# A change to a kernel

A Trainium2 kernel in raw Bass. Each change is traced through the code before it is run; then its result is given, and at the end why.

## The inputs

From the reference program:

~~~python
kernel_name = 'mk_decoder_preln_d2_seqx_r4_22b0cf'
~~~

The reference program's inputs, by name, type and shape:

~~~text
x: float32 [4, 1024, 256]
ctx_1024: float32 [4, 154, 256]
L0_attn_qkv_w: float32 [256, 768]
L0_attn_qkv_b: float32 [768]
L0_attn_w1_write: float32 [256, 64]
L0_attn_w2_write: float32 [256, 64]
L0_attn_w1_read: float32 [256, 64]
L0_attn_w2_read: float32 [256, 64]
L0_attn_kv_geo_w: float32 [256, 512]
L0_attn_out_w: float32 [256, 256]
L0_attn_out_b: float32 [256]
L0_attn_kv_gate: float32 []
L0_attn_mem_scale: float32 [16]
L0_attn_decay_logits: float32 [16]
L0_xattn_Wq: float32 [256, 256]
L0_xattn_bq: float32 [256]
L0_xattn_Wk: float32 [256, 256]
L0_xattn_bk: float32 [256]
L0_xattn_Wv: float32 [256, 256]
L0_xattn_bv: float32 [256]
L0_xattn_Wo: float32 [256, 256]
L0_xattn_bo: float32 [256]
L0_ffn_w1: float32 [1024, 256]
L0_ffn_conv_w: float32 [1024, 1, 3]
L0_ffn_conv_b: float32 [1024]
L0_ffn_w2: float32 [256, 1024]
L1_attn_w_in: float32 [768, 256]
L1_attn_b_in: float32 [768]
L1_attn_w_out: float32 [256, 256]
L1_attn_b_out: float32 [256]
L1_xattn_Wq: float32 [256, 256]
L1_xattn_bq: float32 [256]
L1_xattn_Wk: float32 [256, 256]
L1_xattn_bk: float32 [256]
L1_xattn_Wv: float32 [256, 256]
L1_xattn_bv: float32 [256]
L1_ffn_router_w: float32 [16, 256]
L1_ffn_router_bias: float32 [16]
L1_ffn_up_proj: float32 [16, 256, 128]
L1_ffn_gate_proj: float32 [16, 256, 128]
L1_ffn_down_proj: float32 [16, 128, 256]
L1_ffn_sh_gate: float32 [256, 256]
L1_ffn_sh_up: float32 [256, 256]
L1_ffn_sh_down: float32 [256, 256]
~~~

## The kernel

This version passes the check below. Parts that the changes do not touch are left out, as marked.

~~~python
import math
from contextlib import ExitStack
import numpy as np
import concourse.bass as bass
import concourse.mybir as mybir
F32 = mybir.dt.float32
BF16 = mybir.dt.bfloat16
U32 = mybir.dt.uint32
F32R = mybir.dt.float32r
ALU = mybir.AluOpType
ACT = mybir.ActivationFunctionType
AX = mybir.AxisListType
P = 128
B, T, D, S = 4, 1024, 256, 154
NT = T // P
# ... lines 16 to 21 left out
HALF = 512
# ... lines 23 to 31 left out
HID = 1024
NH = HID // P
# ... lines 34 to 38 left out
ROUND = 12582912.0
# ... lines 40 to 50 left out
    def up(self, name, *key, by=1):
        self.count[name] = self.count.get(name, 0) + by
        self.values[(self.trip, name, *key)] = self.count[name]
        return self.sem(name), by
    def at(self, name, *key):
        return self.sem(name), self.values.get((self.trip, name, *key), 1)
# ... lines 57 to 62 left out
        self.engine, self.met = engine, {}
    def wait_ge(self, sem, value):
        if self.met.get(sem.name, 0) < value:
            self.met[sem.name] = value
            self.engine.wait_ge(sem, value)
class Area:
    def __init__(self, whole, words):
        self.whole, self.words, self.at = whole, words, 0
# ... lines 71 to 88 left out
def widen(ap, n):
    shape = list(ap.shape)
    shape[-1] = n
    return ap.broadcast_to(shape)
# ... lines 93 to 120 left out
def attention_plan(keys, causal, lead, extra, beside, together):
# ... lines 122 to 139 left out
    def add(*pieces):
# ... lines 141 to 184 left out
def build_program(nc, io, known):
    ctx = ExitStack()
    with ctx:
        out_stored = ctx.enter_context(nc.semaphore("out_stored"))
        m = Marks(nc, ctx, known)
        up, at, at_before, at_setup = m.up, m.at, m.at_before, m.at_setup
        sb = lambda name, *shape, dtype=F32: ctx.enter_context(nc.sbuf_tensor(name, [P, *shape], dtype))
        queues = pe, act, dve, pool, sp = [Queue(e) for e in (nc.tensor, nc.scalar, nc.vector, nc.gpsimd, nc.sync)]
        psum = ctx.enter_context(nc.psum_tensor("psum", [P, 8, HALF], F32))
        bank = lambda k: psum[:, k, :]
        banks = lambda k, n: psum[:, k:k + n, :]
        flat_banks = lambda k, n: banks(k, n).rearrange("p a b -> p (a b)")
# ... lines 197 to 200 left out
        ident = resident["ident"]
# ... lines 202 to 207 left out
        rounders = sb("rounders", 3)
# ... lines 209 to 233 left out
        def own(ins, *event):
            name, *key = event or ("dve_step",)
            ins.then_inc(*up(name, *key))
            dve.wait_ge(m.sem(name), m.count[name])
        def pool_own(ins, *event):
            name, *key = event or ("pool_step",)
            ins.then_inc(*up(name, *key))
            pool.wait_ge(m.sem(name), m.count[name])
# ... lines 242 to 244 left out
        setup.at = (STACK + 2) * KD * HALF
        tri = setup.take(2 * P)
        both = ((w1f, w1q), (w2f, w2q))
        FIRST = ("ident", "geo", "qkv", "in_qb", "in_kb", "kv_geo", "pair_spread", "kv_gate", "mem_scale_rows", "head_logits", "logit_rows",
                 "in_vb", "out0", "out0_b")
        def setup_sync():
            load_next(0, "first")
            nc.sync.dma_start(resident["ident"][:, :], io["r_ident"]).then_inc(*up("first_constants_loaded", by=16))
# ... lines 253 to 273 left out
        FOLDED = (("in_vb", "out0", "out0_b"), ("cross_vb", "cross_o", "cross_ob"), ("second_vb", "out1", "out1_b"))
        def fold_tensor(j, place):
            bias, w, _ = FOLDED[j]
# ... lines 277 to 279 left out
        def fold_vector(j, place):
            out = resident[FOLDED[j][2]]
            dve.wait_ge(*at("biases_folded", j))
            nc.vector.tensor_tensor(out[:, :], out[:, :], bank(place)[:, 0:D], ALU.add).then_inc(*up("biases_added", j))
# ... lines 284 to 339 left out
        def norm_half(tag, i0, rows=None):
            norm_variance(tag, i0, HT)
            norm_root(tag, i0, HT)
            if by_scalar(tag, i0):
                nc.vector.scalar_tensor_tensor(out=root_parts(i0, HT)[1], in0=mean_of(i0, HT), scalar=-1.0, in1=rstd[:, i0:i0 + HT],
                                               op0=ALU.mult, op1=ALU.mult).then_inc(*up("vector_norm", "scaled", tag))
# ... lines 346 to 363 left out
        def norm_rows(tag, j, rows=None):
            if tag in SUMMED:
                dve.wait_ge(*at("added", tag, j // 2))
            nc.vector.tensor_scalar(xn[:, j, :], (x if rows is None else rows)[:, j, :], mv[:, 2 * j:2 * j + 1], rstd[:, j:j + 1],
                                    ALU.subtract, ALU.mult).then_inc(*up("vector_norm", "normed", tag, j))
        def root_scalar(tag, half, n=HT):
# ... lines 370 to 388 left out
        def turn_scalar(tag, j):
            act.wait_ge(*at("rows_turned", tag, j))
            dst = xT[:, :, 1 + 2 * P * j:1 + 2 * P * (j + 1)].rearrange("p k (a c) -> p a k c", a=2)
            nc.scalar.copy(dst, turn_bank(tag, j).rearrange("p (a k c) -> p a k c", a=2, k=KD)).then_inc(*up("turned", tag, j))
# ... lines 393 to 413 left out
        area.at = words - (NT + 2) * VW
# ... lines 415 to 419 left out
        area.at = STACK * KD * HALF
# ... lines 421 to 426 left out
        area.at = PAIRS_AT
        q_more_pairs = area.take(CROSS_SLOTS, 2, T, dtype=BF16)
        area.at = PAIRS_AT
# ... lines 430 to 433 left out
        lines_area.at = PAIRS_AT
        L, N = (lines_area.take(2 * NT, 6, H) for _ in range(2))
        lines_area.at = PAIRS_AT + 3 * T + 2 * NT * PAIRS * H
        n2, s0, s1, rn = (lines_area.take(2 * NT * H) for _ in range(4))
        lines_area.at = area.at - 2 * NT * 6 * H
        LN = lines_area.take(2 * NT, 6, H)
        area.at = PAIRS_AT + 2 * SLOTS * T
        key_gate = area.take(KD, T)
        area.at = W1_AT
        w1_wide = area.take(KD, HID)
        area.at = 0
        hq = area.take(NH, T, dtype=BF16)
        absolute, hi = area.take(2, T), area.take(T)
        area.at = PAIRS_AT
        conv = area.take(NH, T)
        area.at = 0
# ... lines 450 to 453 left out
        area.at = WIDE_AT
# ... lines 455 to 496 left out
        def heads_tensor(A, entered, wait):
            a, ring = A.tag, A.ring()
            if entered:
                entered(pe)
                busy_tensor(wait, 7)
# ... lines 502 to 615 left out
        def heads_scalar(A):
            a, ring = A.tag, A.ring()
            nc.scalar.activation(small[:, 420:421], ident[:, 0:1], ACT.Exp)
            for kind, *key in A.plan:
# ... lines 620 to 627 left out
                elif kind == "gather":
# ... lines 629 to 632 left out
                    nc.scalar.copy(kept, bank(7)).then_inc(*up("gathered", a, pair))
                elif kind == "top":
# ... lines 635 to 638 left out
                    nc.scalar.copy(top_rows[0:PARTS * TH, pair % 2, :], bank(ring[(kind, *key)][0]).bitcast(BF16)[0:PARTS * TH, 0:P]).then_inc(*up("top_turned", a, pair))
                elif kind == "turn":
                    k, half = key
                    act.wait_ge(*at("out_spun", a, *key))
                    nc.scalar.copy(oT[:, k, HALF * half:HALF * (half + 1)], bank(ring[(kind, *key)][0])).then_inc(*up("out_turned", a, *key))
# ... lines 644 to 651 left out
        def heads_vector(A):
            a, ring = A.tag, A.ring()
            own(nc.vector.memset(tops, -3e38))
            for kind, *key in A.plan:
# ... lines 656 to 673 left out
                elif kind == "norm":
# ... lines 675 to 682 left out
                    nc.vector.tensor_tensor(out, src[:, :, :, 0:DH], spread(over, 3, DH), ALU.mult).then_inc(*up("normalised", a, pair))
# ... lines 684 to 696 left out
        def heads_gpsimd(A, bias=None):
            a = A.tag
            for kind, *key in A.plan:
# ... lines 700 to 705 left out
                elif kind == "cut":
# ... lines 707 to 715 left out
                    nc.gpsimd.tensor_tensor(column(2), top_rest, column(1), ALU.subtract).then_inc(*up("top_cut", a, pair))
# ... lines 717 to 841 left out
        def sum_scalar(tag, j):
            act.wait_ge(*at("vector_norm", "counted", tag, j))
            nc.scalar.copy(x[:, 2 * j:2 * j + 2, :].rearrange("p i d -> p (i d)"), bank(j)).then_inc(*up("added", tag, j))
        def out_gpsimd(A, bias, rows=None):
            nc.gpsimd.tensor_tensor(x[:, :, :], x[:, :, :] if rows is None else rows, spread(bias, 1, NT), ALU.add).then_inc(*up("filled", A.tag))
# ... lines 847 to 916 left out
        def products_tensor(q):
            pe.wait_ge(*at("products", PRODUCTS_OF[q]))
            for n in (2 * q, 2 * q + 1):
# ... lines 920 to 922 left out
                for i in range(NT):
                    ins = nc.tensor.transpose(dst[0:CR, P * i:P * (i + 1)],
                                              prods.rearrange("p a s h -> p a (s h)")[:, 2 * i + n % 2, q * CR:(q + 1) * CR], ident[:, :])
                ins.then_inc(*up("products_turned", n))
        def memory_tensor(q):
# ... lines 928 to 931 left out
            for n in range(4):
                k, half = divmod(n, 2)
                ins = nc.tensor.matmul(bank(n), resident["pair_spread"][0:CR, q, P * k:P * (k + 1)],
                                       turned_read[0:CR, q, HALF * half:HALF * (half + 1)], start=(q == 0), stop=(q == 2), skip_group_check=True)
# ... lines 936 to 938 left out
        def gated_scalar():
            for j in range(NT // 2):
                act.wait_ge(*at("points", j))
                nc.scalar.copy(lines[:, 2 * j:2 * j + 2, :].rearrange("p a c -> p (a c)"), bank(4 + j)).then_inc(*up("points_copied", j))
            for n, (name, k, half) in enumerate(in_units):
# ... lines 944 to 947 left out
                if name == "geo":
                    ins = nc.scalar.copy(raw_half(k_geo, k, half), bank(n % 4))
                else:
                    dst, bias = {"q": (q_raw, "in_qb"), "k": (k_raw, "in_kb")}[name]
                    ins = nc.scalar.activation(raw_half(dst, k, half), bank(n % 4), ACT.Identity, bias=resident[bias][:, k:k + 1])
# ... lines 953 to 957 left out
            for k in range(KD):
                act.wait_ge(*at("unit_copied", in_units.index(("q", k, 1))))
                nc.scalar.copy(in_halves(Q_HIGH, k), q_raw[:, :, k]).then_inc(*up("queries_high", k))
            for k in range(KD):
                act.wait_ge(*at("queries_rest", k))
                nc.scalar.copy(in_halves(Q_MIDDLE, k), q_raw[:, :, k]).then_inc(*up("queries_middle", k))
# ... lines 964 to 976 left out
        def values_scalar(i0, i1):
            for i in range(i0, i1):
                act.wait_ge(*at("values_projected", i))
                nc.scalar.copy(V_heads[:, i], bank(value_banks[i])[:, 0:D].rearrange("p (h d) -> p h d", d=DH))
                nc.scalar.copy(v_geo[:, i, :], bank(value_banks[i])[:, D:2 * D]).then_inc(*up("values_copied", i))
        def products_scalar(q):
            for n in (2 * q, 2 * q + 1):
# ... lines 984 to 986 left out
                nc.scalar.copy((turned_write, turned_read)[n % 2][0:CR, q, :], flat_banks(4 + 2 * (n % 2), 2)[0:CR, :]).then_inc(*up("products_copied", n))
# ... lines 988 to 991 left out
        def keys_high(n):
            k, half = divmod(n, 2)
            act.wait_ge(*at("keys_full", n))
            nc.scalar.copy(half_of(k_cut[:, K_HIGH], k, half), raw_half(k_raw, k, half)).then_inc(*up("keys_high", n))
        def keys_middle(n):
            k, half = divmod(n, 2)
            act.wait_ge(*at("keys_rest", n))
            nc.scalar.copy(half_of(k_cut[:, K_MIDDLE], k, half), raw_half(k_raw, k, half)).then_inc(*up("keys_middle", n))
        def in_halves(j, k):
            return q_cut[:, j, k].rearrange("p (half t) -> p half t", half=2)
        def cut_whole(high, middle, low, whole):
            pool_own(nc.gpsimd.tensor_copy(high, whole))
            pool_own(nc.gpsimd.tensor_tensor(whole, whole, high, ALU.subtract))
            pool_own(nc.gpsimd.tensor_copy(middle, whole))
            return nc.gpsimd.tensor_tensor(low, whole, middle, ALU.subtract)
# ... lines 1007 to 1020 left out
        def gate_values(n):
            two, by_head = slice(2 * n, 2 * n + 2), lambda v: v.rearrange("p i (h d) -> p i h d", d=DH)
            pool.wait_ge(*at("gate_ready"))
            pool_own(nc.gpsimd.tensor_tensor(by_head(v_geo)[:, two], by_head(v_geo)[:, two], spread(gate[:, two, :], 3, DH), ALU.mult))
            nc.gpsimd.tensor_tensor(V_heads[:, two], V_heads[:, two], by_head(v_geo)[:, two], ALU.add).then_inc(*up("values_ready_own", n))
            if n == 3:
                pool.wait_ge(*at("values_ready_own", n))
        def gated_vector():
# ... lines 1029 to 1031 left out
            for i, (k0, n) in enumerate(((0, 3), (3, 2), (5, 1))):
                nc.vector.tensor_tensor(L[:, :, k0:k0 + n, :], spread(one[:, :, i, :], 2, n), two[:, :, i + 1:4, :], ALU.mult)
                ins = nc.vector.tensor_tensor(N[:, :, k0:k0 + n, :], one[:, :, i + 1:4, :], spread(two[:, :, i, :], 2, n), ALU.mult)
# ... lines 1035 to 1038 left out
            own(nc.vector.tensor_tensor(flat(L), flat(L), flat(N), ALU.subtract))
            own(nc.vector.tensor_tensor(flat(N), flat(L), flat(L), ALU.mult))
            nc.vector.tensor_reduce(n2.rearrange("p (a h) -> p a h", h=H), N.rearrange("p a k h -> p a h k"), AX.X, ALU.add) \
# ... lines 1042 to 1048 left out
            own(nc.vector.tensor_tensor(s1, s1, n2, ALU.mult))
            own(nc.vector.tensor_tensor(s0, s0, s1, ALU.add))
            own(nc.vector.tensor_scalar(s0, s0, 0.5, 1e-12, ALU.mult, ALU.max))
# ... lines 1052 to 1054 left out
            for k in range(6):
                nc.vector.tensor_tensor(by(LN, 0)[:, :, k, :], by(L, 0)[:, :, 5 - k, :], rnv[:, :, 0, :], ALU.mult)
                ins = nc.vector.scalar_tensor_tensor(out=by(LN, 1)[:, :, k, :], in0=by(L, 1)[:, :, k, :], scalar=J_SIGN[k],
                                                     in1=rnv[:, :, 1, :], op0=ALU.mult, op1=ALU.mult)
# ... lines 1059 to 1068 left out
            for k in range(KD):
                dve.wait_ge(*at("queries_high", k))
                nc.vector.tensor_tensor(q_raw[:, :, k], q_raw[:, :, k], in_halves(Q_HIGH, k), ALU.subtract).then_inc(*up("queries_rest", k))
# ... lines 1072 to 1080 left out
        def queries_low(k):
            dve.wait_ge(*at("queries_middle", k))
            own(nc.vector.tensor_tensor(in_halves(Q_LOW, k), q_raw[:, :, k], in_halves(Q_MIDDLE, k), ALU.subtract), "queries_cut", k)
        def gate_vector():
            dve.wait_ge(*at("gates_turned"))
            nc.vector.tensor_scalar(gate[:, :, :], gate_bank, resident["kv_gate"][:, 0:1], None, ALU.mult).then_inc(*up("gate_ready"))
        def lines_product(p):
            s, n = sum(6 - before for before in range(p)), 6 - p
            nc.vector.tensor_tensor(prods[:, :, s:s + n, :], spread(LN[:, :, p, :], 2, n), LN[:, :, p:6, :], ALU.mult).then_inc(*up("products", p))
        def scan_lines(q):
            dve.wait_ge(*at("products_copied", 2 * q))
            nc.vector.tensor_tensor_scan(turned_write[0:CR, q, :], widen(decay[0:CR, :], T), turned_write[0:CR, q, :],
                                         0.0, ALU.mult, ALU.add).then_inc(*up("scanned", q))
        def read_lines(q):
# ... lines 1095 to 1098 left out
            nc.vector.tensor_tensor(read[:, 1:T], read[:, 1:T], turned_write[0:CR, q, 0:T - 1], ALU.mult).then_inc(*up("read_lines", q))
        def keys_full(n):
# ... lines 1101 to 1103 left out
            own(nc.vector.scalar_tensor_tensor(out=geo, in0=part, scalar=resident["kv_gate"][:, 0:1], in1=geo, op0=ALU.mult, op1=ALU.mult))
            nc.vector.tensor_tensor(raw, raw, geo, ALU.add).then_inc(*up("keys_full", n))
        def keys_rest(n):
# ... lines 1107 to 1109 left out
            nc.vector.tensor_tensor(raw, raw, half_of(k_cut[:, K_HIGH], k, half), ALU.subtract).then_inc(*up("keys_rest", n))
        def keys_low(n):
            k, half = divmod(n, 2)
            dve.wait_ge(*at("keys_middle", n))
            nc.vector.tensor_tensor(half_of(k_cut[:, K_LOW], k, half), raw_half(k_raw, k, half), half_of(k_cut[:, K_MIDDLE], k, half), ALU.subtract) \
# ... lines 1115 to 1138 left out
        def context_scalar(n, src):
            act.wait_ge(*at("context_projected", n))
            if n == KD:
                for i, size in enumerate(CTX):
                    ins = nc.scalar.copy(V_ctx_heads[0:size, i], src[0:size, D * i:D * (i + 1)].rearrange("p (h d) -> p h d", d=DH))
            else:
                for j, bias in enumerate(("cross_kb", "cross_kb_swapped")):
                    ins = nc.scalar.activation(k_turn[:, n, j], src[:, S * j:S * (j + 1)], ACT.Identity, bias=resident[bias][:, n:n + 1])
            ins.then_inc(*up("context_copied", "own", n))
        def context_gpsimd(n):
            pool.wait_ge(*at("context_copied", "own", n))
            if n < KD:
                nc.gpsimd.tensor_tensor(k_turn[:, n, 0], k_turn[:, n, 0], resident["cos"][:, 0:S], ALU.mult)
                pool_own(nc.gpsimd.tensor_tensor(k_turn[:, n, 1], k_turn[:, n, 1], resident["sin"][:, 0:S], ALU.mult))
                pool_own(nc.gpsimd.tensor_tensor(k_turn[:, n, 0], k_turn[:, n, 0], k_turn[:, n, 1], ALU.add))
                pool_own(cut_whole(ctx_cut[:, K_HIGH, n], ctx_cut[:, K_MIDDLE, n], ctx_cut[:, K_LOW, n], k_turn[:, n, 0]))
# ... lines 1155 to 1168 left out
        def cross_scalar():
            for n, (k, half) in enumerate(cross_units):
                act.wait_ge(*at("cross_rotated", n))
                nc.scalar.copy(half_of(q_cut[:, Q_HIGH], k, half), raw_half(q_raw, k, half)).then_inc(*up("cross_high", n))
# ... lines 1173 to 1176 left out
        def cross_middle(n):
            k, half = cross_units[n]
            act.wait_ge(*at("cross_rest", n))
            nc.scalar.copy(half_of(q_cut[:, Q_MIDDLE], k, half), raw_half(q_raw, k, half)).then_inc(*up("cross_middle", n))
            act.wait_ge(*at("cross_middle", n))
            nc.scalar.copy(half_of(q_cut[:, Q_MIDDLE_TOO], k, half), half_of(q_cut[:, Q_MIDDLE], k, half)).then_inc(*up("cross_middle", "again", n))
        def cross_vector():
            for n, (k, half) in enumerate(cross_units):
                dve.wait_ge(*at("cross_projected", n))
                for j, (bias, wave) in enumerate((("cross_qb", "cos"), ("cross_qb_swapped", "sin"))):
                    ins = nc.vector.scalar_tensor_tensor(out=rot[:, j, :], in0=bank(cross_banks[n] + j), scalar=resident[bias][:, k:k + 1],
                                                         in1=resident[wave][:, HALF * half:HALF * (half + 1)], op0=ALU.add, op1=ALU.mult)
                own(ins)
                own(nc.vector.tensor_tensor(raw_half(q_raw, k, half), rot[:, 0, :], rot[:, 1, :], ALU.add), "cross_rotated", n)
# ... lines 1191 to 1195 left out
        def cross_rest(n):
# ... lines 1197 to 1199 left out
            nc.vector.tensor_tensor(raw, raw, half_of(q_cut[:, Q_HIGH], k, half), ALU.subtract).then_inc(*up("cross_rest", n))
        def cross_gpsimd():
            for n, (k, half) in enumerate(cross_units):
                pool.wait_ge(*at("cross_middle", n))
                nc.gpsimd.tensor_tensor(half_of(q_cut[:, Q_LOW], k, half), raw_half(q_raw, k, half), half_of(q_cut[:, Q_MIDDLE], k, half), ALU.subtract) \
                    .then_inc(*up("cross_cut", n))
        def cross_queries(k, low=True):
            if low:
                sp.wait_ge(*at("cross_cut", 2 + k))
                sp.wait_ge(*at("cross_middle", "again", 2 + k))
# ... lines 1210 to 1213 left out
        q_top, q_inv, q_scale, q_last = (small[:, 400 + NT * j:400 + NT * (j + 1)] for j in range(4))
        hidden_banks = lambda mm: flat_banks(2 * (mm % 3), 2)
        fed = lambda i: bank(2 + i // 2)[:, D * (i % 2):D * (i % 2 + 1)]
        def quantiser(w_inverse, *event):
            own(nc.vector.reciprocal(q_scale, q_top))
            own(nc.vector.tensor_scalar(q_scale, q_scale, 127.0, None, ALU.mult), *event)
            own(nc.vector.tensor_scalar(q_inv, q_top, 1.0 / 127.0, w_inverse, ALU.mult, ALU.mult))
        def busy_tensor(n, place=6):
            for _ in range(n):
                nc.tensor.matmul(bank(place).rearrange("p (a c) -> p a c", c=P), ident_bf[:, :], spread(ident_bf[:, :], 1, 4), start=True, stop=True, skip_group_check=True)
        def feed_tensor():
            busy_tensor(27)
            pe.wait_ge(*at("numbers_scaled"))
            busy_tensor(7)
# ... lines 1228 to 1230 left out
            for mm in range(NH):
# ... lines 1232 to 1236 left out
            pe.wait_ge(*at("convolved", NH - 2))
            busy_tensor(20)
            pe.wait_ge(*at("activated", NH - 1))
            for i in range(NT):
                ins = nc.tensor.transpose(flat_banks(4, 2)[:, P * i:P * (i + 1)], conv[:, NH - 1, P * i:P * (i + 1)], ident[:, :])
            ins.then_inc(*up("tops_turned", 0))
            pe.wait_ge(*at("raised", NH - 2))
            for i in range(NT):
                ins = nc.tensor.transpose(flat_banks(0, 2)[:, P * i:P * (i + 1)], hi[:, P * i:P * (i + 1)], ident[:, :])
            ins.then_inc(*up("tops_turned", 1))
            busy_tensor(8)
            pe.wait_ge(*at("hidden_scale"))
            for i in range(NT):
                ins = nc.tensor.matmul(flat_banks(6, 2)[:, P * i:P * (i + 1)], widen(q_scale[:, i:i + 1], P), ident[:, :], start=True, stop=True)
# ... lines 1251 to 1274 stand in the diff
                turn_scalar("quantised", j)
            for mm in range(NH + 1):
                if mm < NH:
                    act.wait_ge(*at("hidden_projected", mm))
                    nc.scalar.activation(conv[:, mm, :], hidden_banks(mm), ACT.Identity, bias=resident["conv_b"][:, mm:mm + 1],
                                         scale=resident["conv_w"][:, mm, 1:2]).then_inc(*up("middle", mm))
                if mm:
                    act.wait_ge(*at("convolved", mm - 1))
                    nc.scalar.activation(conv[:, mm - 1, :], conv[:, mm - 1, :], ACT.Silu).then_inc(*up("activated", mm - 1))
                if 0 < mm < NH:
                    act.wait_ge(*at("activated", mm - 1))
# ... lines 1286 to 1296 stand in the diff
            turn_scalar("feed", 0)
            turn_scalar("feed", 1)
            root_scalar("feed", 1)
            second_high(0)
            turn_scalar("feed", 2)
            turn_scalar("feed", 3)
        def feed_vector():
            dve.wait_ge(*normed("cross", HT - 1))
            dve.wait_ge(*normed("cross", NT - 1))
            own(nc.vector.tensor_reduce(q_top, xn[:, :, :], AX.X, ALU.max, apply_absolute_value=True))
            own(nc.vector.tensor_scalar(q_top, q_top, 1e-5, None, ALU.max))
            quantiser(wscale[:, 0:1], "numbers_scaled")
            for i in range(NT):
                ins = nc.vector.tensor_scalar(xn[:, i, :], xn[:, i, :], q_scale[:, i:i + 1], ROUND, ALU.mult, ALU.add)
            own(ins)
            for i in range(NT):
                nc.vector.tensor_scalar(xn[:, i, :], xn[:, i, :], ROUND, q_inv[:, i:i + 1], ALU.subtract, ALU.mult).then_inc(*up("vector_norm", "normed", "quantised", i))
            w = resident["conv_w"]
            for mm in range(NH + 1):
                if mm < NH:
                    c, h = conv[:, mm, :], hidden_banks(mm)
                    dve.wait_ge(*at("middle", mm))
                    own(nc.vector.scalar_tensor_tensor(out=c[:, 1:T], in0=h[:, 0:T - 1], scalar=w[:, mm, 0:1], in1=c[:, 1:T],
                                                       op0=ALU.mult, op1=ALU.add))
                    nc.vector.scalar_tensor_tensor(out=c[:, 0:T - 1], in0=h[:, 1:T], scalar=w[:, mm, 2:3], in1=c[:, 0:T - 1],
                                                   op0=ALU.mult, op1=ALU.add).then_inc(*up("convolved", mm))
                if mm >= 3:
                    dve.wait_ge(*at("absolute", mm - 2))
                    if mm > 3:
                        dve.wait_ge(*at("raised", mm - 3))
                    nc.vector.tensor_tensor(hi, hi, absolute[:, (mm - 2) % 2], ALU.max).then_inc(*up("raised", mm - 2))
            dve.wait_ge(*at("tops_turned", 0))
            own(nc.vector.tensor_reduce(q_top, flat_banks(4, 2).rearrange("p (i b) -> p i b", i=NT), AX.X, ALU.max, apply_absolute_value=True))
            dve.wait_ge(*at("tops_turned", 1))
            own(nc.vector.tensor_reduce(q_last, flat_banks(0, 2).rearrange("p (i b) -> p i b", i=NT), AX.X, ALU.max))
# ... lines 1332 to 1344 stand in the diff
                                                   op0=ALU.mult, op1=ALU.add))
                norm_vector("feed", i)
        second_units = [(name, k, half) for k in range(KD) for half in range(2) for name in ("k", "q")]
        second_parts = {"q": (slice(0, D), "second_qb", q_cut, q_raw, (Q_HIGH, Q_MIDDLE, Q_LOW)),
                        "k": (slice(D, 2 * D), "second_kb", k_cut, k_raw, (K_HIGH, K_MIDDLE, K_LOW))}
        def second_unit_tensor(n):
            name, k, half = second_units[n]
            if n < 4:
                pe.wait_ge(*at("turned", "feed", 3 if n else 1))
            project_turned(bank(n), resident["qkv1"][:, :, second_parts[name][0]], k, "feed", half).then_inc(*up("second_projected", n))
        def second_tensor():
            for n in range(1, len(second_units)):
                second_unit_tensor(n)
            pe.wait_ge(*at("second_rest", 0))
            busy_tensor(2, 0)
# ... lines 1360 to 1365 left out
        def second_values_scalar(i):
            act.wait_ge(*at("second_values", i))
            nc.scalar.copy(V_heads[:, i], bank(i % 4)[:, 0:D].rearrange("p (h d) -> p h d", d=DH)).then_inc(*up("values_ready_second", i))
# ... lines 1369 to 1376 left out
        def second_high(n):
            name, k, half = second_units[n]
            _, bias, cut, _, parts = second_parts[name]
            act.wait_ge(*at("second_projected", n))
            nc.scalar.activation(half_of(cut[:, parts[0]], k, half), bank(n), ACT.Identity, bias=resident[bias][:, k:k + 1]).then_inc(*up("second_high", n))
        def second_middle(n):
# ... lines 1383 to 1385 left out
            nc.scalar.copy(half_of(cut[:, parts[1]], k, half), raw_half(rest, k, half)).then_inc(*up("second_middle", n))
# ... lines 1387 to 1396 left out
        def second_rest(n):
            name, k, half = second_units[n]
            _, bias, cut, rest, parts = second_parts[name]
            dve.wait_ge(*at("second_high", n))
            nc.vector.scalar_tensor_tensor(out=raw_half(rest, k, half), in0=bank(n), scalar=resident[bias][:, k:k + 1],
                                           in1=half_of(cut[:, parts[0]], k, half), op0=ALU.add, op1=ALU.subtract).then_inc(*up("second_rest", n))
        def first_cut(n):
# ... lines 1404 to 1406 left out
            nc.vector.tensor_tensor(half_of(cut[:, parts[2]], k, half), raw_half(rest, k, half), half_of(cut[:, parts[1]], k, half), ALU.subtract) \
                .then_inc(*up("second_rest", "cut", n))
        def second_gpsimd():
            pool.wait_ge(*at("vector_norm", "normed", "feed", NT - 1))
            for n, (name, k, half) in enumerate(second_units):
                _, _, cut, rest, parts = second_parts[name]
                if n >= 4:
                    pool.wait_ge(*at("second_rest", "cut", 3))
                    pool.wait_ge(*at("second_middle", n))
                    nc.gpsimd.tensor_tensor(half_of(cut[:, parts[2]], k, half), raw_half(rest, k, half), half_of(cut[:, parts[1]], k, half), ALU.subtract) \
# ... lines 1417 to 1437 left out
        def wide_context_tensor(n, dst):
# ... lines 1439 to 1444 left out
            else:
# ... lines 1446 to 1450 left out
                else:
                    ins = project(dst[:, 0:S], lambda k: widen(resident["wide_qb"][:, k:k + 1], P), wide_kT)
            ins.then_inc(*up("wide_projected", n))
        def wide_context_vector(n, src):
            dve.wait_ge(*at("wide_projected", n))
            if n == 0:
                for mm in range(KD):
                    ins = nc.vector.tensor_scalar(wide_kT[:, mm, :], src[:, S * mm:S * (mm + 1)], resident["wide_kb"][:, mm:mm + 1], None, ALU.add)
            elif n == 1:
                for i, size in enumerate(CTX):
                    ins = nc.vector.tensor_tensor(wide_v[0:size, i, :], src[0:size, D * i:D * (i + 1)], resident["wide_vb"][0:size, :], ALU.add)
# ... lines 1462 to 1466 left out
        def wide_tensor():
            pe.wait_ge(*at("wide_context", "second", 3))
            for i in range(NT + 2):
# ... lines 1470 to 1477 left out
                if 0 <= i - 1 < NT:
                    j = i - 1
                    if j == 0:
                        busy_tensor(4, 7)
# ... lines 1482 to 1485 left out
                    nc.tensor.transpose(t_bank[:, 0:P], E[:, j % 2, 0:P], ident[:, :])
                    nc.tensor.transpose(t_bank[0:CTX[1], P:2 * P], E[:, j % 2, P:S], ident[:, :]).then_inc(*up("wide_probs", j))
# ... lines 1488 to 1502 left out
        def wide_scalar():
# ... lines 1504 to 1506 left out
            for i in range(NT + 1):
                if i < NT:
# ... lines 1509 to 1511 left out
                    nc.scalar.activation(E[:, i % 2, :], bank(4 + i % 2)[:, 0:S], ACT.Exp, bias=wide_top[:, i:i + 1], scale=WSCALE,
# ... lines 1513 to 1515 left out
                if i:
# ... lines 1517 to 1520 left out
                    nc.scalar.copy(ET[:, j % 2, 0, :], bank(6 + j % 2)[:, 0:P])
                    nc.scalar.copy(ET[0:CTX[1], j % 2, 1, :], bank(6 + j % 2)[0:CTX[1], P:2 * P]).then_inc(*up("wide_turned", j))
# ... lines 1523 to 1533 left out
        def wide_largest(i):
            dve.wait_ge(*at("wide_scored", i))
            own(nc.vector.tensor_reduce(wide_top[:, i:i + 1], bank(4 + i % 2)[:, 0:S], AX.X, ALU.max))
            nc.vector.tensor_scalar(wide_top[:, i:i + 1], wide_top[:, i:i + 1], -WSCALE, None, ALU.mult).then_inc(*up("wide_top", i))
        def wide_vector():
# ... lines 1539 to 1543 left out
            for i in range(1, NT + 2):
# ... lines 1545 to 1550 left out
                if i >= 2:
# ... lines 1552 to 1555 left out
                    nc.vector.scalar_tensor_tensor(out=x[:, j, :], in0=bank(j % 2)[:, 0:D], scalar=wide_sum[:, j:j + 1], in1=x[:, j, :],
                                                   op0=ALU.mult, op1=ALU.add).then_inc(*up("wide_added", j))
# ... lines 1558 to 1567 left out
        rounded.at = PADDED
# ... lines 1569 to 1579 left out
        silu, full = plain.take(2, HALF), plain.take(2, HALF)
        hid_high, hid_low = rounded.take(4, HALF), rounded.take(4, HALF)
# ... lines 1582 to 1623 left out
        def expert_gpsimd():
            def cut(e, columns, parts):
                hi_w, lo_w = high[e % 2][:, columns], low[e % 2][:, columns]
                n = (columns.stop - columns.start) // len(parts)
                for j, source in enumerate(parts):
                    shape = lambda v: v[:, j * n:(j + 1) * n] if len(source.shape) == 2 else \
                        v[:, j * n:(j + 1) * n].rearrange("p (a e) -> p a e", a=KD)
                    pool_own(nc.gpsimd.tensor_copy(shape(hi_w), source))
                    ins = nc.gpsimd.tensor_tensor(shape(lo_w), source, shape(hi_w.bitcast(F32)), ALU.subtract)
                    if j + 1 < len(parts):
                        pool_own(ins)
# ... lines 1635 to 1649 left out
        def product(dst, a_parts, b_parts, start, stop):
            for n, (i, j) in enumerate(((0, 0), (0, 1), (1, 0))):
                ins = nc.tensor.matmul(dst, a_parts[i], b_parts[j], start=start and n == 0, stop=stop and n == 2, skip_group_check=True)
# ... lines 1653 to 1659 left out
        def expert_tensor():
# ... lines 1661 to 1671 left out
            def out_rows(half):
# ... lines 1673 to 1675 left out
                for i in range(4 * half, 4 * half + 4):
                    for k in range(KD):
                        ins = nc.tensor.transpose(out_row(i)[:, P * k:P * (k + 1)], out_turned[:, half, k, P * (i % 4):P * (i % 4 + 1)], ident[:, :])
                    if i % 2:
                        ins.then_inc(*up("rows_turned", "out", i // 2))
            for u in range(2 * LAST + 2):
                e, half = divmod(u, 2)
                place = 2 * (u % 2)
                if u == 0:
                    busy_tensor(8, 3)
# ... lines 1686 to 1688 left out
                elif u == 2 * SHARED:
                    pe.wait_ge(*at("combined"))
                    pe.wait_ge(*at("unit_multiplied", u - 2))
                    for i in range(NT):
                        ins = nc.tensor.transpose(flat_banks(0, 2)[0:NE, P * i:P * (i + 1)], comb[:, i, :], ident[:, :])
# ... lines 1694 to 1701 left out
                for j in range(2):
                    for a in range(KD):
                        w0 = j * D + a * ED
                        ins = product(bank(place + j), [v[e % 2][:, w0:w0 + ED] for v in (high, low)],
                                      [v[:, a, HALF * half:HALF * (half + 1)] for v in (x_high, x_low)], a == 0, a == KD - 1)
# ... lines 1707 to 1721 left out
        def round_rows(half):
            cols = slice(HALF * half, HALF * (half + 1))
            act.wait_ge(*at("turned", "wide", 2 * half + 1))
            nc.scalar.copy(x_high[:, :, cols], xT[:, :, 1 + cols.start:1 + cols.stop]).then_inc(*up("x_rounded", half))
        def rest_of_rows(half):
            cols = slice(HALF * half, HALF * (half + 1))
            dve.wait_ge(*at("x_rounded", half))
            nc.vector.tensor_tensor(x_low[:, :, cols], xT[:, :, 1 + cols.start:1 + cols.stop], x_high[:, :, cols].bitcast(F32), ALU.subtract) \
                .then_inc(*up("x_cut", half))
        def expert_scalar():
            for u in range(2 * LAST + 2):
                if u == 2 * SHARED:
                    act.wait_ge(*at("weights_turned"))
                    nc.scalar.copy(combT[0:NE, :], flat_banks(0, 2)[0:NE, :]).then_inc(*up("combine_turned"))
# ... lines 1736 to 1742 left out
                nc.scalar.copy(hid_high[:, u % 4, :], full[:, u % 2, :]).then_inc(*up("unit_rounded", u))
# ... lines 1744 to 1749 left out
            for k in range(KD):
                ins = nc.scalar.copy(out_turned[:, 0, k, :], summed(0, k))
# ... lines 1752 to 1755 left out
            nc.scalar.copy(out_turned[:, 1, 0, :], summed(1, 0)).then_inc(*up("turned", "sums", 1))
        def expert_vector():
            rest_of_rows(1)
            def best_two():
                dve.wait_ge(*at("routed"))
                own(nc.vector.tensor_tensor(logits, bank(4)[:, 0:NT * NE].rearrange("p (i e) -> p i e", e=NE),
                                            spread(resident["router_b"][:, :], 1, NT), ALU.add), "logits")
# ... lines 1763 to 1765 left out
                nc.vector.tensor_tensor(pr[:, 0, :], best[:, :, 1], best[:, :, 0], ALU.subtract).then_inc(*up("best_gap"))
# ... lines 1767 to 1769 left out
            def unit(u):
# ... lines 1771 to 1776 left out
                ins = nc.vector.tensor_tensor(value, silu[:, u % 2, :], bank(2 * (u % 2) + 1), ALU.mult)
                ins.then_inc(*up("unit_multiplied", u))
                dve.wait_ge(*at("unit_multiplied", u))
                if e >= SHARED:
                    dve.wait_ge(*at(ROW_LOADED[e % 2], e))
                    nc.vector.tensor_tensor(value, value, row[e % 2][:, HALF * half:HALF * (half + 1)], ALU.mult).then_inc(*up("unit_full", u))
# ... lines 1783 to 1786 left out
                nc.vector.tensor_tensor(hid_low[:, u % 4, :], value, hid_high[:, u % 4, :].bitcast(F32), ALU.subtract).then_inc(*up("unit_ready", u))
# ... lines 1788 to 1792 left out
            own(nc.vector.tensor_scalar(pr[:, 0, :], pr[:, 1, :], 1.0, None, ALU.add))
            own(nc.vector.reciprocal(pr[:, 2, :], pr[:, 0, :]))
            own(nc.vector.tensor_tensor(pr[:, 3, :], pr[:, 1, :], pr[:, 2, :], ALU.mult))
# ... lines 1796 to 1798 left out
            for j, o in ((0, comb), (1, onehot)):
                ins = nc.vector.tensor_tensor(o, o, spread(pr[:, 2 + j, :], 2, NE), ALU.mult)
            own(ins)
            nc.vector.tensor_tensor(comb, comb, onehot, ALU.add).then_inc(*up("combined"))
# ... lines 1803 to 1818 left out
            for i in range(NT):
# ... lines 1820 to 1823 left out
                nc.vector.tensor_tensor(x[:, i, :], x[:, i, :], out_row(i), ALU.add).then_inc(*up("out_ready", i))
        own_heads, cross_heads, second_heads = (heads[tag] for tag in ("own", "cross", "second"))
        def turn_context():
            for k in range(KD):
                for i, n in enumerate(CTX):
                    ins = nc.tensor.transpose(bank(3)[:, k * 256 + P * i:k * 256 + P * i + n], ctx_rows[0:n, i, P * k:P * (k + 1)], ident[0:n, 0:n])
            ins.then_inc(*up("context_turned"))
        def tensor_program(b):
# ... lines 1832 to 1840 left out
            out_tensor(own_heads, "own", resident["out0"])
            turn_tensor("own", 0)
            turn_tensor("own", 1)
            cross_tensor(0)
            turn_tensor("own", 2)
            turn_tensor("own", 3)
            cross_tensor(1)
            pe.wait_ge(*at("cross_rotated", 0))
            busy_tensor(14, cross_banks[0])
# ... lines 1850 to 1859 left out
        def scalar_program():
            act.wait_ge(*at("context_turned"))
            nc.scalar.copy(ctxT[:, :, :], bank(3).rearrange("p (k s) -> p k s", k=KD)[:, :, 0:S]).then_inc(*up("context_columns"))
# ... lines 1863 to 1884 left out
            heads_vector(second_heads)
            out_vector("second", later=True)
            wide_vector()
            expert_vector()
        def gpsimd_program(b):
            if b:
                pool.wait_ge(out_stored, OUT_STORED * b)
                pool.wait_ge(*at_before("x_loaded", "next"))
                pool.wait_ge(*at_before("second_x_loaded", "next"))
            if b == 0:
                pool.wait_ge(*at_setup("biases_added", 0))
            out_gpsimd(own_heads, resident["out0_b"][:, :], x_next)
            gated_gpsimd()
            heads_gpsimd(own_heads)
# ... lines 1899 to 1904 stand in the diff
        def sync_program(b):
            heads_sync(own_heads, gated_queries, gated_keys)
            context_sync()
            heads_sync(cross_heads, cross_queries, cross_keys)
            heads_sync(second_heads, second_queries, second_keys)
            expert_sync(b)
        setup_sync()
        setup_tensor()
        setup_scalar()
        setup_vector()
        setup_gpsimd()
        for b in range(B):
            m.trip = b
            tensor_program(b)
# ... lines 1919 to 1927 left out
def constants():
# ... lines 1929 to 1941 left out
    return {"ident": np.eye(P, dtype=np.float32), "tri": tri, "iota": rows(np.arange(NE, dtype=np.float32)),
            "pair_spread": np.ascontiguousarray(np.repeat(pair_sum, DH, 2)), "cos": turned(cos), "sin": turned(sin)}
def kernel(**i):
# ... lines 1945 to 1953 left out
    resident = {
# ... lines 1955 to 1968 left out
        "conv_w": tiles(i[F0 + "conv_w"].reshape(HID, 3)), "conv_b": tiles(i[F0 + "conv_b"].reshape(HID, 1)).reshape(P, NH),
# ... lines 1970 to 1997 left out
~~~

## The check

Each version is built for the chip and then run in the instruction-level simulator with its race detector on. The run must end, and the outputs must be finite and agree with the reference within bounds. A version can fail by a data race, a semaphore race, a deadlock, NaN or inf, wrong values, a read of memory that it has not written, or a refusal by the build. The simulator fills memory that was never written with NaN and refuses most reads of bytes that still belong to an earlier tile.

## Change 1, to the kernel above

~~~diff
--- before.py
+++ after.py
@@ -1251,24 +1251,35 @@
                 if i % 4 == 3:
                     ins.then_inc(*up("rows_spread", i // 4))
             busy_tensor(6, 0)
-            for mm in range(NH):
-                pe.wait_ge(*at(QUANTISED[by_scalar_rounded(mm)], mm))
+            for mm in HIDDEN_ORDER:
+                pe.wait_ge(*at(QUANTISED[rounder_of(mm)], mm))
                 for i in range(NT):
                     ins = nc.tensor.matmul(fed(i), hq[:, mm, P * i:P * (i + 1)], w2q[:, mm, :],
-                                           start=(mm == 0 and i % 2 == 0), stop=(mm == NH - 1), skip_group_check=True)
+                                           start=(mm == HIDDEN_ORDER[0] and i % 2 == 0), stop=(mm == NH - 1), skip_group_check=True)
                     if mm == NH - 1 and i % 2:
                         ins.then_inc(*up("fed", i // 2))
-                if mm == 0:
-                    busy_tensor(6, 0)
+                if mm in HIDDEN_ORDER[0:3]:
+                    busy_tensor(4, 0)
             busy_tensor(26)
             for j in range(NT // 2):
                 turn_tensor("feed", j)
                 if j == 1:
                     second_unit_tensor(0)
                     busy_tensor(2)
-        QUANTISED = ("even_quantised", "odd_quantised")
-        def by_scalar_rounded(mm):
-            return mm % 2 == 1 and mm < NH - 1
+        GPSIMD_SCALED, SCALAR_ROUNDED, GPSIMD_ROUNDED = (1, 3), (0, 2, 1), 3
+        HIDDEN_ORDER = (0, 2, 1, 3, 4, 5, 6, 7)
+        QUANTISED = {"vector": "vector_quantised", "scalar": "scalar_quantised", "gpsimd": "gpsimd_quantised"}
+        def rounder_of(mm):
+            return "scalar" if mm in SCALAR_ROUNDED else "gpsimd" if mm == GPSIMD_ROUNDED else "vector"
+        def feed_gpsimd():
+            for mm in GPSIMD_SCALED:
+                pool.wait_ge(*at("scales_copied", 1))
+                ins = nc.gpsimd.tensor_tensor(conv[:, mm, :], conv[:, mm, :], absolute[:, 0, :], ALU.mult)
+                if mm == GPSIMD_ROUNDED:
+                    pool_own(ins)
+                    nc.gpsimd.tensor_scalar(hq[:, mm, :], conv[:, mm, :], ROUND, ROUND, ALU.add, ALU.subtract).then_inc(*up(QUANTISED["gpsimd"], mm))
+                else:
+                    ins.then_inc(*up("hidden_scaled_too", mm))
         def feed_scalar():
             nc.scalar.activation(small[:, 432:433], ident[:, 0:1], ACT.Silu)
             for j in range(NT // 2):
@@ -1286,11 +1297,14 @@
                     if mm >= 4:
                         act.wait_ge(*at("raised", mm - 3))
                     nc.scalar.activation(absolute[:, (mm - 1) % 2] if mm > 1 else hi, conv[:, mm - 1, :], ACT.Abs).then_inc(*up("absolute", mm - 1))
-            for mm in range(1, NH - 1, 2):
-                act.wait_ge(*at("hidden_scaled", mm))
+            for half in range(2):
+                act.wait_ge(*at("rows_spread", half))
+                nc.scalar.copy(absolute[:, 0, HALF * half:HALF * (half + 1)], bank(6 + half)).then_inc(*up("scales_copied", half))
+            for mm in SCALAR_ROUNDED:
+                act.wait_ge(*at("hidden_scaled_too" if mm in GPSIMD_SCALED else "hidden_scaled", mm))
                 nc.scalar.activation(conv[:, mm, :], conv[:, mm, :], ACT.Identity, bias=rounders[:, 0:1]).then_inc(*up("hidden_raised", mm))
                 act.wait_ge(*at("hidden_raised", mm))
-                nc.scalar.activation(hq[:, mm, :], conv[:, mm, :], ACT.Identity, bias=rounders[:, 1:2]).then_inc(*up(QUANTISED[1], mm))
+                nc.scalar.activation(hq[:, mm, :], conv[:, mm, :], ACT.Identity, bias=rounders[:, 1:2]).then_inc(*up(QUANTISED["scalar"], mm))
             nc.scalar.activation(small[:, 432:433], ident[:, 0:1], ACT.Sqrt)
             root_scalar("feed", 0)
             norm_rows_scalar("feed")
@@ -1332,13 +1346,13 @@
             own(nc.vector.scalar_tensor_tensor(out=q_top, in0=q_last, scalar=1e-5, in1=q_top, op0=ALU.max, op1=ALU.max))
             quantiser(wscale[:, 1:2], "hidden_scale")
             dve.wait_ge(*at("rows_spread", 1))
-            for mm in range(NH):
-                ins = nc.vector.tensor_tensor(conv[:, mm, :], conv[:, mm, :], flat_banks(6, 2), ALU.mult)
-                if by_scalar_rounded(mm):
-                    ins.then_inc(*up("hidden_scaled", mm))
-                else:
-                    own(ins)
-                    nc.vector.tensor_scalar(hq[:, mm, :], conv[:, mm, :], ROUND, ROUND, ALU.add, ALU.subtract).then_inc(*up(QUANTISED[0], mm))
+            for mm in HIDDEN_ORDER:
+                if mm not in GPSIMD_SCALED:
+                    nc.vector.tensor_tensor(conv[:, mm, :], conv[:, mm, :], flat_banks(6, 2), ALU.mult).then_inc(*up("hidden_scaled", mm))
+            for mm in HIDDEN_ORDER:
+                if rounder_of(mm) == "vector":
+                    dve.wait_ge(*at("hidden_scaled", mm))
+                    nc.vector.tensor_scalar(hq[:, mm, :], conv[:, mm, :], ROUND, ROUND, ALU.add, ALU.subtract).then_inc(*up(QUANTISED["vector"], mm))
             for i in range(NT):
                 dve.wait_ge(*at("fed", i // 2))
                 own(nc.vector.scalar_tensor_tensor(out=x[:, i, :], in0=fed(i), scalar=q_inv[:, i:i + 1], in1=x[:, i, :],
@@ -1899,6 +1913,7 @@
             cross_gpsimd()
             heads_gpsimd(cross_heads, resident["cross_ob"][:, :])
             nc.gpsimd.tensor_copy(w1_wide, w1q[:, :, :]).then_inc(*up("weights_wide"))
+            feed_gpsimd()
             second_gpsimd()
             heads_gpsimd(second_heads, resident["out1_b"][:, :])
             expert_gpsimd()
~~~

### Trace

1. The hunks, in order.
- Hunk 1 (PE): the matmul loop runs over `HIDDEN_ORDER` and waits on three semaphores by rounder. `start` is keyed on `HIDDEN_ORDER[0]`. `busy_tensor(4, 0)` follows each of the first three. It touches banks 2-5 (`fed`), bank 0 and `hq`.
- - Same hunk: constants, `rounder_of`, and a new `feed_gpsimd` that touches `conv[:, 1]`, `conv[:, 3]`, `absolute[:, 0]`, `hq[:, 3]`, and the semaphores `scales_copied`, `hidden_scaled_too`, `gpsimd_quantised` and, through `pool_own`, `pool_step`.
- Hunk 2 (ACT): copies banks 6 and 7 into `absolute[:, 0]`, then rounds mm = 0, 2, 1.
- Hunk 3 (DVE): scales 0, 2, 4, 5, 6, 7, then rounds 4, 5, 6, 7.
- Hunk 4: `feed_gpsimd()` is placed between `weights_wide` and `second_gpsimd()`.

2. Does every chunk get scaled and rounded exactly once? Scaled: DVE takes 0, 2, 4, 5, 6, 7 and GpSimd takes 1, 3. Rounded: ACT takes 0, 2, 1; GpSimd takes 3; `rounder_of` gives "vector" for 4, 5, 6, 7. All eight `hq` chunks are written once, under the event that PE asks for.

3. Do the counts agree with the order of increments? In a trip, `hidden_scaled` goes 0→1, 2→2, 4→3, 5→4, 6→5, 7→6. ACT waits for 1 and 2; DVE waits for 3, 4, 5, 6. `scalar_quantised` goes 0→1, 2→2, 1→3, and PE asks in that same order. `gpsimd_quantised` reaches 1 for chunk 3. `vector_quantised` goes 4→1 through 7→4. `hidden_scaled_too` reaches 1, from chunk 1 only. Each semaphore has one incrementing engine, and later trips add the same amounts through `self.count`. No wait can be met by another chunk's increment.

4. Can the engines block in a circle? PE sends `rows_spread` 0 and 1 before waiting for any quantised chunk. ACT needs only those for `scales_copied`. GpSimd waits for `scales_copied` 1, then scales chunk 1 and signals it. ACT waits for `hidden_scaled` 0 and 2 from DVE, then for chunk 1. GpSimd handles chunk 3 without asking ACT again. DVE needs `rows_spread` 1 and its own events. On Pool, `weights_wide` comes before `feed_gpsimd`, so the hidden projection is not held up by the new function. `second_gpsimd` needs "normed feed", which comes after. No cycle.

5. Is `absolute[:, 0]` free when ACT overwrites it? Abs results for k = 1..6 use slot `k % 2`, so slot 0 holds k = 2, 4, 6. DVE reads k = 6 at mm = 8: `nc.vector.tensor_tensor(hi, hi, absolute[:, (mm - 2) % 2], ALU.max)`, signalled as "raised" 6. PE runs `pe.wait_ge(*at("raised", NH - 2))` before `tops_turned` 1 and before the spread matmuls, so ACT's wait on `rows_spread` follows that read. The two copies fill columns 0..511 and 512..1023, exactly the 1024 that GpSimd reads. Its wait on half 1 is a count of 2, so both copies have landed.

6. Does the longer life of `absolute` collide with an alias? `hq` takes 8 × 1024 bf16 = 4096 words from 0, and `absolute` comes after it, so writing `hq` does not touch the scales. Later users of this region are partly left out. What is printed: feed rows need `fed`, and `fed` needs all chunks. Chunk 3 signals after GpSimd's own read of `absolute`; chunk 1 reaches PE through ACT. So second-attention writes that depend on the feed norm follow both reads.

7. Are `conv[:, 1]` and `conv[:, 3]` settled when GpSimd reads them? Silu wrote them, and PE waited for "activated" `NH - 1` before the spread; the count covers earlier Silu results on ACT. Abs reads them on ACT, and DVE's "raised" waits cover those. For chunk 3, `pool_own(ins)` waits before `tensor_scalar` reads it back. For chunk 1, ACT waits on `hidden_scaled_too` before its in-place add. Both are ordered.

8. Are the GpSimd operands legal? All of them (`conv`, `absolute`, `hq`) are SBUF. The Trainium skill's PSUM page bars GpSimd from PSUM, and the copy into `absolute` respects that. Adding and subtracting 12582912 is the same rounding as on DVE. The result is an integer, within 127 by design, which bf16 holds exactly.

9. Does each scaled chunk meet the right scale? The spread matmul is `widen(q_scale[:, i:i + 1], P)` against `ident`, which puts `q_scale[n, i]` in column n of every partition. An F32 copy keeps it. The GpSimd product therefore uses the same numbers as `flat_banks(6, 2)`.

10. Is accumulation intact under the new order? The first chunk is still 0, so even i starts each bank with `start`, and odd i finds bits cleared and overwrites. Chunk 7 is last and carries `stop` and the "fed" increments. The filler matmuls go to bank 0, whose transposed `hi` was reduced into `q_last` before `hidden_scale`. Banks 4 and 5 were reduced into `q_top` before that too.

11. Can `busy_tensor(26)`, at its default place 6, overwrite the scales too early? It is issued after PE waited for `vector_quantised` 7, which follows `hidden_scaled` 7 and hence DVE's last read of banks 6-7. ACT's copies precede `scales_copied` 1, then Pool, then `gpsimd_quantised` 3, which PE waited for. Both readers are done.

12. Do ACT and DVE meet on banks 6 and 7? ACT copies bank 7 after `rows_spread` 1; DVE reads `flat_banks(6, 2)` after the same event. No wait separates these reads. ACT's copy of bank 6 overlaps only PE's writes of bank 7, a different bank, but may still run when DVE starts. The Trainium skill's PSUM page states that a ScalarE read with a VectorE read on one bank and quadrant also raises a collision on the chip. So this is a real hardware hazard. In the data sense both are reads and no order can change the values. Whether the simulator's race detector reports two reads in one bank is not settled by the printed lines.

13. Do removed waits leave something open? DVE lost `own(ins)` between scaling and rounding, but `dve.wait_ge(*at("hidden_scaled", mm))` replaces it for 4..7. Chunks 0 and 2 are read next by ACT behind the same event. The later `x` update waits on "fed" as before. Whether the left-out lines still name `by_scalar_rounded` is not visible. The number of semaphores in use cannot be formed either; the names grow by three.

14. Weighing. Counts, order, lifetimes and arithmetic all close. The riskiest new access is the `absolute[:, 0]` overwrite, closed by PE's wait on "raised" 6. What remains is the pair of unordered reads of bank 7, which is a fault only if the check treats two reads of a bank as a conflict. The forecast is a pass, with a bank conflict as the main alternative.

Verdict before the run: it passes the check (chance of passing: 69 in 100).

### Result

The version failed with a data race.

~~~text
PsumBankConflict: PSUM bank conflict (core 0): DVE READ(psum) and the earlier Activation READ(psum) both use PSUM bank 6, partitions 0-31, and nothing orders them: the earlier instruction is Activation instruction #305 and engine DVE is only synchronized with Activation instructions through #304.
Prior Instruction I-5580 : ACT TensorCopy wait:S[rows_spread]>=1 out=[dt.float32@work_set+4096:[[28200, 128], [1, 512]]] in=[dt.float32@psum_set+3072:[[4096, 128], [1, 512]]]  update:S[scales_copied]++1
Current Instruction I-7227 : DVE TensorTensor wait:S[rows_spread]>=2 out=[dt.float32@work_set+12288:[[28200, 128], [1, 1024]]] in=[dt.float32@work_set+12288:[[28200, 128], [1, 1024]], dt.float32@psum_set+3072:[[4096, 128], [1, 1024]]] op=AluOpType.mult  update:S[hidden_scaled]++1
~~~

## Trying a fix

Step 12 found it. The message's Activation `TensorCopy` reads 512 words from `psum_set+3072`, bank 6; the DVE `TensorTensor` reads 1024 there, having waited only for `rows_spread` >= 2. DVE must await both copies, hence `scales_copied` 1, which also covers bank 7.

~~~diff
--- before.py
+++ after.py
@@ -1346,5 +1346,5 @@
             own(nc.vector.scalar_tensor_tensor(out=q_top, in0=q_last, scalar=1e-5, in1=q_top, op0=ALU.max, op1=ALU.max))
             quantiser(wscale[:, 1:2], "hidden_scale")
-            dve.wait_ge(*at("rows_spread", 1))
+            dve.wait_ge(*at("scales_copied", 1))
             for mm in HIDDEN_ORDER:
                 if mm not in GPSIMD_SCALED:
~~~

The second copy's increment follows both ACT reads, and ACT issued that copy only after `rows_spread` 1, so PE's writes stay ordered before DVE's multiply. No circle arises: the copies need only PE's spread, which needs `hidden_scale`, signalled by DVE earlier. Both increments come from ACT, so counts hold. The remaining risk is another fault that this early stop hid, in GpSimd's new accesses or in left-out lines. Chance of passing: 88 in 100.

The patched version passed the check.

The pass confirms that an order between ACT's copies and DVE's first product was what the check found lacking; the patched version was not run on a chip. The patch cures the fault for banks 6 and 7 alike, since one product reads both. It gives up any overlap of DVE's scaling with the copies, while GpSimd and ACT keep the work the change gave them. The printed lines show no other place to mend.

## Why change 1 failed

Two engines reading one PSUM bank and quadrant need an order between them, reads against reads included: the Trainium skill's PSUM page measures ScalarE-read with VectorE-read as `PSUM_COLLISION`, with mostly wrong data, so a run on a chip would be harmed if the reads overlap. Before the change DVE was the sole reader of the spread scales in these banks, so a wait on PE was enough.

The trace in hindsight. Step 12 found the pair and cited the page that forbids it, then set it aside: "In the data sense both are reads and no order can change the values." The page denies the comfort in this, since colliding readers mostly get wrong data. The check fails a version for a data race, and the page names reads against reads, so a failure was the likelier forecast in step 14.

Step 14 is false where it says that "Counts, order, lifetimes and arithmetic all close" and that what remains is the reads of bank 7. The reads of bank 6 are unordered too, as step 12 had allowed in saying that ACT's copy of it "may still run when DVE starts". DVE's wait for `rows_spread` 2 orders it after neither copy.

Step 11 holds, but its question is only PE's overwrite: it places both readers before `busy_tensor(26)` and leaves the order between them to step 12.

To carry over. When a change gives a PSUM bank a second reading engine, look for an order between the two readers, by a wait or a chain of waits; a shared wait on the writer does not order them, and unordered reads of one bank and quadrant by two engines conflict.
